# A change to a kernel

A Trainium2 kernel in raw Bass. Each change is traced through the code before it is run; then its result is given, and at the end why.

## The inputs

The reference program's inputs, by name, type and shape:

~~~text
x: float32 [1, 256, 256]
ctx_768: float32 [1, 4096, 192]
L0_xattn_prompt: float32 [1, 64, 256]
L0_xattn_w_prompt: float32 [256, 192]
L0_xattn_w_img: float32 [256, 192]
L0_xattn_w_q: float32 [256, 512]
L0_xattn_w_k: float32 [192, 512]
L0_xattn_w_v: float32 [192, 512]
L0_xattn_w_out: float32 [512, 256]
L0_xattn_b_out: float32 [256]
L0_attn_Wq_down: float32 [256, 1024]
L0_attn_Wk_down: float32 [256, 1024]
L0_attn_Wv_down: float32 [256, 1024]
L0_attn_Wq_up_c: float32 [64, 8]
L0_attn_Wq_up_e: float32 [64, 8]
L0_attn_Wk_up_c: float32 [64, 8]
L0_attn_Wk_up_e: float32 [64, 8]
L0_attn_Wv_up: float32 [64, 16]
L0_attn_Wc: float32 [256, 256]
L0_ffn_gate_w: float32 [256, 8]
L0_ffn_base_wgu: float32 [256, 1408]
L0_ffn_base_wd: float32 [704, 256]
L0_ffn_exp_wgu: float32 [8, 256, 1408]
L0_ffn_exp_wd: float32 [8, 704, 256]
~~~

## The kernel

This version passes the check below. Parts that the changes do not touch are left out, as marked.

~~~python
import math
from contextlib import ExitStack
import numpy as np
import concourse.bass as bass
from concourse import mybir
F32 = mybir.dt.float32
F32R = mybir.dt.float32r
ALU = mybir.AluOpType
ACT = mybir.ActivationFunctionType
AX_X = mybir.AxisListType.X
P = 128
T, C = 256, 256
TT, CC = T // P, C // P
D_CTX = 192
REST = D_CTX - P
N_CTX, N_PROMPT = 4096, 64
KEYS = N_CTX + N_PROMPT + T
JT = (KEYS + P - 1) // P
CHUNK = 512
NCH = (KEYS + CHUNK - 1) // CHUNK
XH, XD = 8, 64
PAIRS = XH // 2
AH, AL, AD = 16, 64, 16
AG = AH // 4
WPAD = C + 16
E, I = 8, 704
IFULL, ITAIL = I // P, I % P
ICH = IFULL + 1
EPS = 1e-5
NEG = -1e30
def keys_of(c):
    return min(CHUNK, KEYS - c * CHUNK)
def tiles_of(c):
    return range(4 * c, min(4 * c + 4, JT))
def rows_of(jt):
    return min(P, KEYS - jt * P)
def place(p, c):
    return p * NCH + (c if p == 0 else (c + 1) % NCH)
RAW = ((0, 1), (1, 2), (2, 4), (4, 6), (6, 8))
KEYS_AT = {0: NCH - 1} | {4 * c + 3: c for c in range(NCH - 1)}
LOOKS_AT = {}
# ... lines 42 to 45 left out
LAG = 3
VG = [(_jt, min(_jt + 2, JT)) for _jt in range(0, JT, 2)]
def values_at(n):
    g, odd = divmod(n - JT - LAG - 2, 2)
    return g if not odd and 0 <= g < len(VG) else None
def rope_tables():
    half = AD // 2
# ... lines 53 to 57 left out
    for r in range(4):
# ... lines 59 to 61 left out
        tab[swapped, :T] = sin.T * np.tile(np.float32([-1, 1]), half // 2)[:, None]
# ... lines 63 to 66 left out
def perceiver(nc, x, ctxT, promptT, w_prompt, w_img, w_q, w_k, w_v, w_out, b_out, wdT, ups, w_c,
              gate_w, base_wgu, base_wd, exp_wgu, exp_wd, rope, out):
    with ExitStack() as stack:
        sem_of = {}
        def sem(name):
            sem_of[name] = stack.enter_context(nc.semaphore(name))
            return sem_of[name]
        top = [0]
        def at(name, shape, dt, offset=None):
            size = int(np.prod(shape[1:])) * 4
            if offset is None:
                offset = base + top[0]
                top[0] += (size + 31) // 32 * 32
            return nc.alloc_sbuf_tensor_at(name, shape, dt, offset=offset)
        def psum(name):
            return stack.enter_context(nc.psum_tensor(name, [P, 512], F32))
        base = (nc.sbuf_base + 31) // 32 * 32
        ks_at = base + top[0]
        ks = at("ks", [P, 2, N_CTX], F32R)
        v_at = base + top[0]
        v = at("v", [P, JT, 4 * XD], F32)
        c_at = base + top[0]
        c1h = at("c1h", [P, KEYS], F32R)
        c1l = at("c1l", [P, KEYS], F32R)
        cr = at("cr", [P, KEYS], F32R)
        ks8 = at("ks8", [P, 2, 2, KEYS - N_CTX], F32R)
        qs_at = base + top[0]
        qh = at("qh", [P, XH, T], F32R)
        ql = at("ql", [P, XH, T], F32R)
        wk1h, wk1l, wkrh, wkrl = (at(n, [P, 512], F32R) for n in ("wk1h", "wk1l", "wkrh", "wkrl"))
        wv_at = base + top[0]
        wv1h, wv1l, wvrh, wvrl = (at(n, [P, 512], F32R) for n in ("wv1h", "wv1l", "wvrh", "wvrl"))
        weff = {n: at("weff_" + n, [P, CC, AH * 32], F32) for n in ("q", "k")}
        weff["v"] = at("weff_v", [P, CC, C], F32)
        ident_at = base + top[0]
        ident = at("ident", [P, P], F32)
        mask = at("mask", [P, 2 * P], F32)
        ones = at("ones", [P, P], F32)
        onesr = at("onesr", [P, P], F32R)
        gsel = at("gsel", [P, XD], F32)
        RING = 8
        ering_at = base + top[0]
        ering = at("ering", [P, RING, 512], F32)
        mb_at = base + top[0]
        mb = at("mb", [P, 2, 512], F32)
        xn = at("xn", [P, TT, C], F32, mb_at)
        xnT = at("xnT", [P, CC, T], F32, mb_at + TT * C * 4)
        diag = at("diag", [P, 512], F32R)
        den = at("den", [P, 512], F32)
        pvs = at("pvs", [P, T], F32)
        rden = at("rden", [P, T], F32)
        ot_at = base + top[0]
        ot = at("ot", [P, PAIRS, T], F32)
        xs = at("xs", [P, TT, C], F32)
        bb = at("bb", [P, C], F32)
        mx = at("mx", [P, 4, NCH], F32)
        m4 = at("m4", [P, 2, 4], F32)
        st = at("st", [P, TT, 6], F32)
        ag = at("ag", [P, TT, 2], F32)
        sd = at("sd", [P, TT], F32)
        rs = at("rs", [P, TT], F32)
        epst = at("epst", [P, 1], F32)
        spare = at("spare", [P, 1], F32)
        iota8 = at("iota8", [P, E], F32)
        gatew = at("gatew", [P, CC, E], F32)
        bdq = at("bdq", [P, 2, 32], F32)
        bdk = at("bdk", [P, 2, 32], F32)
        bdv = at("bdv", [P, 2, AD], F32)
        assert base + top[0] <= nc.sbuf_usable_end, (base + top[0], nc.sbuf_usable_end)
        wdt_s = at("wdt_s", [P, 3, 8, C], F32, ering_at)
        assert ering_at + 3 * 8 * C * 4 <= ot_at
        stage = [ks_at]
        def staged(name, shape):
            stage[0] += int(np.prod(shape[1:])) * 4
            assert stage[0] <= v_at
            return at(name, shape, F32, stage[0] - int(np.prod(shape[1:])) * 4)
        wq = staged("wq", [P, CC, XH * XD])
        xn0 = staged("xn0", [P, TT, C])
        wraw = staged("wraw", [P, 4, 512])
        wimg = at("wimg", [P, CC, D_CTX], F32, v_at + 8 * 2 * CHUNK * 4)
        wprm = at("wprm", [P, CC, D_CTX], F32, v_at + 8 * 2 * CHUNK * 4 + CC * D_CTX * 4)
        assert 8 * 2 * CHUNK * 4 + 2 * CC * D_CTX * 4 <= JT * 4 * XD * 4
        xnT0 = at("xnT0", [P, CC, T], F32, ot_at)
        prm = at("prm", [P, CC, N_PROMPT], F32, ot_at + CC * T * 4)
        assert CC * (T + N_PROMPT) <= PAIRS * T
        wout = at("wout", [P, PAIRS, C], F32, wv_at)
        raw = at("raw", [P, 8, 2, CHUNK], F32, v_at)
        SLOT = (CC * 2 * I + ICH * C) * 4
        s2_at = ks_at + 4 * SLOT
        assert c_at <= s2_at and s2_at + (3 * 2048 + AH * 3 * P) * 4 <= qs_at
        s2 = at("s2", [P, 3, 2048], F32, s2_at)
        pt = at("pt", [P, AH, 3 * P], F32, s2_at + 3 * 2048 * 4)
# ... lines 159 to 163 left out
        identr = at("identr", [P, P], F32R, qs_at + 30208)
        q2m = at("q2m", [P, 4, AG, T], F32, ering_at)
        v2 = at("v2", [P, TT, WPAD], F32, qs_at + 16384)
        wc = at("wc", [P, AG, C], F32, qs_at + 18560)
# ... lines 168 to 175 left out
        NSLOT = 4
# ... lines 177 to 180 left out
        def expert_buffer(name, shape, dt=F32R):
            ffn[0] += int(np.prod(shape[1:])) * 4
            assert ffn[0] <= ident_at
            return at(name, shape, dt, ffn[0] - int(np.prod(shape[1:])) * 4)
# ... lines 185 to 212 left out
        bank = [psum(f"bank{i}") for i in range(8)]
        ST, PJ, PR, PV, DEN = bank[0:3], bank[3], bank[4:6], bank[6], bank[7]
        XT = PR
        x_in, wdt_in, up_in, qw_in, cw_in, kw_in, vw_in, misc_in = (sem(n) for n in (
            "x_in", "wdt_in", "up_in", "qw_in", "cw_in", "kw_in", "vw_in", "misc_in"))
# ... lines 218 to 222 left out
        const_ready, bd_zero, bd_ready = sem("const_ready"), sem("bd_zero"), sem("bd_ready")
        fold_done, fold_out = sem("fold_done"), sem("fold_out")
        ln_ready, sd_ready, xn_ready, xt_done, xt_ready = (
            sem("ln_ready"), sem("sd_ready"), sem("xn_ready"), sem("xt_done"), sem("xt_ready"))
        dchain = sem("dchain")
# ... lines 228 to 230 left out
        chi, c1lo, c1lo8, crlo = sem("chi"), sem("c1lo"), sem("c1lo8"), sem("crlo")
# ... lines 232 to 239 left out
        den_out, pv_out, db_done, ot_ready = sem("den_out"), sem("pv_out"), sem("db_done"), sem("ot_ready")
        xo_done, xb_ready = sem("xo_done"), sem("xb_ready")
        kb_done, k2_ready = sem("kb_done"), sem("k2_ready")
        qk_done, qk_ready, v2_done, v2_ready = sem("qk_done"), sem("qk_ready"), sem("v2_done"), sem("v2_ready")
        s2_done, nb2_ready, p2_ready = sem("s2_done"), sem("nb2_ready"), sem("p2_ready")
        q2_ready, q2m_zero, q2m_ready, mask_ready = sem("q2_ready"), sem("q2m_zero"), sem("q2m_ready"), sem("mask_ready")
        rdx_ready, rt_done, rt_ready = sem("rdx_ready"), sem("rt_done"), sem("rt_ready")
        tp_done, tpa, tpd = sem("tp_done"), sem("tpa"), sem("tpd")
        y2_done, y2_ready, o2_done = sem("y2_done"), sem("y2_ready"), sem("o2_done")
        lg_done, ex_ready, ng_ready, cw_ready = sem("lg_done"), sem("ex_ready"), sem("ng_ready"), sem("cw_ready")
        gu_done, sg_ready, hid_ready, yd_done, acc_ready = (
            sem("gu_done"), sem("sg_ready"), sem("hid_ready"), sem("yd_done"), sem("acc_ready"))
        xh_ready, xl_ready, xt1_ready = sem("xh_ready"), sem("xl_ready"), sem("xt1_ready")
        guh, gul, wdh, wdl = sem("guh"), sem("gul"), sem("wdh"), sem("wdl")
        block = stack.enter_context(nc.Block())
        st_at, st_free = {}, []
        def takes(what, release, count):
            st_at[what] = len(st_free)
            st_free.append((release, count))
        for g in range(len(VG)):
            takes(("values", 0, g), vp_out, g + 1)
        for i in range(3):
            takes(("fold", i), fold_out, i + 1)
        for n in range(PAIRS * JT):
            takes(("scores", n), mid_ready, n + 1)
            if values_at(n) is not None:
                takes(("values", 1, values_at(n)), vp_out, len(VG) + values_at(n) + 1)
            if n % JT == LAG + 1 and n > JT:
                takes(("den", n // JT - 1), dsp_ready, n // JT)
        takes(("den", PAIRS - 1), ot_ready, PAIRS)
        def st_bank(*what):
            return ST[st_at[what] % 3]
        def key_cols(p, h, rows, lo, hi):
            if lo >= N_CTX:
                return ks8[rows, p % 2, h, lo - N_CTX:hi - N_CTX]
            return ks[rows, h, lo:hi]
        QP = (PV, DEN)
        def of_head(q, i, h):
            return q[:, 4 * i:4 * i + 4, :].rearrange("p (a two) t -> p a two t", two=2)[:, :, h, :]
        def quads(n):
            return n // JT * ((JT + 3) // 4) + n % JT // 4 + 1
        ALL = slice(0, P)
        LOOK_ORDER = [(c, k) for j in sorted(LOOKS_AT) for c, k in LOOKS_AT[j]]
        def looked(p, c, k):
            return 4 * NCH * p + (4 * c + k if p == 0 else LOOK_ORDER.index((c, k)))
        def expert(e):
            return (base_wgu, base_wd) if e == 0 else (exp_wgu[e - 1], exp_wd[e - 1])
        def GU(n):
            return bank[n % 6]
        def Y(e, tt):
            return bank[6 + (e + (tt if e == E else 0)) % 2][:, tt * C:(tt + 1) * C]
        def gate_up_pieces(e, main, tail):
            raw = wgu[e % NSLOT]
            return ((raw[:, :, 0:2 * P], main[e % 2][:, :, 0:2 * P]),
                    (raw[:, :, 2 * P:IFULL * P], main[e % 2][:, :, 2 * P:IFULL * P]),
                    (raw[:, :, IFULL * P:I], tail[e % 2][:, :, :]))
        def pt_dst(i):
            return pt[:, :, :].rearrange("p h k -> p (h k)")[:, 512 * i:512 * i + 512]
        @block.sync
        def _(sp):
            sp.dma_start(xs[:, :, :], x.rearrange("(t p) c -> p t c", p=P)).then_inc(x_in, 16)
            sp.dma_start(wq[:, :, :], w_q.rearrange("(a p) n -> p a n", p=P)).then_inc(qw_in, 16)
            def context_in(i):
                a, b = RAW[i]
                for part in range(2):
                    rows = P if part == 0 else REST
                    sp.dma_start(raw[0:rows, a:b, part, :],
                                 ctxT[part * P:part * P + rows, a * CHUNK:b * CHUNK].rearrange(
                                     "p (c k) -> p c k", k=CHUNK)).then_inc(raw_in[i], 16)
            def key_value_weights(i, w, arrived):
                sp.dma_start(wraw[:, 2 * i, :], w[0:P, :]).then_inc(arrived, 16)
                for half in range(2):
                    sp.dma_start(wraw[64 * half:64 * half + REST, 2 * i + 1, :], w[P:D_CTX, :]).then_inc(arrived, 16)
# ... lines 313 to 322 left out
            for h in range(2):
# ... lines 324 to 326 left out
                for n, bd in ((0, bdq), (1, bdk)):
                    sp.dma_start(bd[rows, h, 0:8], ups[2 * n]).then_inc(up_in, 16)
                    sp.dma_start(bd[rows, h, 8:16], ups[2 * n + 1]).then_inc(up_in, 16)
                sp.dma_start(bdv[rows, h, :], ups[4]).then_inc(up_in, 16)
            for n in range(3):
                sp.dma_start(wdt_s[:, n, :, :], wdT[n].rearrange("(k p) c -> p k c", p=P)).then_inc(wdt_in, 16)
            sp.dma_start(bb[:, :], b_out.rearrange("(a c) -> a c", a=1).broadcast_to([P, C])).then_inc(misc_in, 16)
            sp.dma_start(gatew[:, :, :], gate_w.rearrange("(a p) e -> p a e", p=P)).then_inc(misc_in, 16)
            sp.wait_ge(vp_out, 2 * len(VG))
            sp.dma_start(wout[:, :, :], w_out.rearrange("(a p) c -> p a c", p=P)).then_inc(wout_in, 16)
            for e in range(E + 1):
                s = e % NSLOT
# ... lines 339 to 355 left out
        def _(pool):
            pool.memset(ident[:], 0.0).then_inc(const_ready, 1)
            pool.memset(mask[:], 0.0).then_inc(const_ready, 1)
            pool.memset(ones[:], 1.0).then_inc(const_ready, 1)
# ... lines 360 to 388 left out
        CONST = 6 + E
        @block.scalar
        def _(act):
            def ln_root(n):
                for tt in range(TT):
                    act.wait_ge(ln_ready, TT * n + tt + 1)
                    act.activation(sd[:, tt:tt + 1], ag[:, tt, 1:2], ACT.Sqrt, bias=epst[:, 0:1]).then_inc(sd_ready, 1)
            def load_table(function):
                act.activation(spare[:, :], epst[:, :], function)
            def xt_copy(n, ct, xnT):
                act.wait_ge(xt_done, CC * n + ct + 1)
                act.activation(xnT[:, ct, :], XT[ct][:, 0:T], ACT.Copy).then_inc(xt_ready, 1)
            act.wait_ge(const_ready, CONST)
            ln_root(0)
            xt_copy(0, 0, xnT0)
            xt_copy(0, 1, xnT0)
            def weights_hi(i):
                act.wait_ge((kw_in, vw_in)[i], 48)
                for k, w in enumerate(((wk1h, wkrh), (wv1h, wvrh))[i]):
                    act.activation(w[:, :], wraw[:, 2 * i + k, :], ACT.Copy).then_inc(whi, 1)
            def queries_hi(i):
                act.wait_ge(qp_done, i + 1)
                for h in range(2):
                    for half in range(2):
                        rows, to = slice(64 * h, 64 * h + 64), slice(64 * half, 64 * half + 64)
                        act.activation(of_head(qh, i, h)[to], QP[i][rows, :].rearrange("p (a t) -> p a t", a=2),
                                       ACT.Copy).then_inc(qh_ready, 1)
            def context_hi(c):
                cols = slice(c * CHUNK, c * CHUNK + keys_of(c))
                if c < NCH - 1:
                    act.wait_ge(raw_in[[a <= c < b for a, b in RAW].index(True)], 32)
                    first, rest = raw[:, c, 0, :], raw[0:REST, c, 1, :]
                else:
                    act.wait_ge(xc_done, 1)
                    first, rest = PV[:, 0:keys_of(c)], DEN[0:REST, 0:keys_of(c)]
                act.activation(c1h[:, cols], first, ACT.Copy).then_inc(chi, 1)
                act.activation(cr[0:REST, cols], rest, ACT.Copy).then_inc(chi, 1)
            weights_hi(0)
            queries_hi(0)
            context_hi(0)
            weights_hi(1)
            def values_out(half, g):
                a, b = VG[g]
                act.wait_ge(vp_done, half * len(VG) + g + 1)
                if half == 0:
                    c = min(a // 4, NCH - 2)
                    act.wait_ge(crlo, c + 1)
                    act.wait_ge(c1lo, c + 1)
                ps = st_bank("values", half, g)
                r = rows_of(b - 1)
                act.activation(v[0:r, a:b, :], ps[0:r, 0:256 * (b - a)].rearrange("p (j d) -> p j d", d=4 * XD),
                               ACT.Copy).then_inc(vp_out, 1)
            def keys_hi(p, c, h):
                w = keys_of(c)
                rows = slice(64 * h, 64 * h + 64)
                act.wait_ge(kp_done, place(p, c) + 1)
                act.activation(key_cols(p, h, rows, c * CHUNK, c * CHUNK + w), PJ[rows, 0:w], ACT.Copy).then_inc(khi, 1)
            def mb_copy(p):
                act.wait_ge(mb_done, p + 1)
                if p >= 2:
                    act.wait_ge(mid_ready, JT * (p - 1))
                act.activation(mb[:, p % 2, :], PR[0][:, :], ACT.Copy).then_inc(mb_ready, 1)
            for c in range(NCH):
                if c + 1 < NCH:
                    context_hi(c + 1)
                if c == 1:
                    queries_hi(1)
                keys_hi(0, c, 0)
                keys_hi(0, c, 1)
                for g in range(2 * c, min(2 * c + 2, len(VG))):
                    values_out(0, g)
            for i, (nm, ct) in enumerate((("q", 0), ("q", 1), ("k", 0), ("k", 1))):
                ps = st_bank("fold", i) if i < 3 else PV
                act.wait_ge(fold_done, i + 1)
                act.activation(weff[nm][:, ct, :], ps[:, :], ACT.Copy).then_inc(fold_out, 1)
            act.wait_ge(fold_done, 5)
            act.activation(weff["v"][:, :, 0:C], DEN[:, :].rearrange("p (a m) -> p a m", a=CC), ACT.Copy).then_inc(fold_out, 1)
            mb_copy(0)
            def exp_tile(n):
                r = rows_of(n % JT)
                act.wait_ge(mid_ready, n + 1)
                e = ering[0:r, n % RING, :]
                act.activation(e, e, ACT.Exp, scale=XD ** -0.5).then_inc(e_ready, 1)
            def sums_out(p):
                act.wait_ge(pv_done, JT * (p + 1))
                if p:
                    act.wait_ge(ot_ready, p)
                act.activation(pvs[:, :], PV[:, 0:T], ACT.Copy).then_inc(pv_out, 1)
            for n in range(PAIRS * JT):
                p, j = divmod(n, JT)
                ahead = p + 1 < PAIRS
                if j == 0 and p:
# ... lines 481 to 493 left out
                if j == LAG + 1 and p:
                    act.wait_ge(db_done, p)
                    act.activation(rden[:, :], st_bank("den", p - 1)[:, 0:T], ACT.Copy).then_inc(dsp_ready, 1)
            sums_out(PAIRS - 1)
            def gate_up_hi(e, k):
                if k == 0:
                    act.wait_ge(ffn_in[e % NSLOT], 64 * (e // NSLOT + 1))
                    if e >= 2:
                        act.wait_ge(gu_done, ICH * (e - 1))
                raw, part = gate_up_pieces(e, gu_h, gt_h)[k]
                act.activation(part, raw, ACT.Copy).then_inc(guh, 1)
            load_table(ACT.Sqrt)
            act.wait_ge(pv_done, PAIRS * JT)
            for m, src in ((mask4[:, :, :], mask[:, P:2 * P].rearrange("p (a k) -> p a k", a=1).broadcast_to([P, 4, P])),
                           (mask2[:, :, :], mask[:, :].rearrange("p (a k) -> p a k", a=1).broadcast_to([P, 2, 2 * P])),
                           (identr[:, :], ident[:, :])):
                act.activation(m, src, ACT.Copy).then_inc(mask_ready, 1)
            ln_root(1)
            xt_copy(1, 0, xnT)
            load_table(ACT.Exp)
            for i in range(2):
                act.wait_ge(kb_done, i + 1)
                act.activation(k2[:, 2 * i:2 * i + 2, :], bank[5 + i][:, :].rearrange("p (g t) -> p g t", g=2),
                               ACT.Copy).then_inc(k2_ready, 1)
            act.wait_ge(qk_ready, 4)
            act.wait_ge(q2m_zero, 4)
            for r in (1, 3):
                act.activation(q2m[32 * r:32 * r + 32, r, :, :], q2[32 * r:32 * r + 32, :, :], ACT.Copy).then_inc(q2m_ready, 1)
            act.wait_ge(v2_done, 1)
            act.activation(v2[:, :, 0:C], bank[4][:, :].rearrange("p (t c) -> p t c", t=TT), ACT.Copy).then_inc(v2_ready, 1)
            for b in range(12):
                heads, w = heads_of(b)
# ... lines 526 to 532 left out
            for i in TP_BY_ACT:
                act.wait_ge(tp_done, i + 1)
                act.activation(pt_dst(i), bank[TP_BANK[i]][:, :], ACT.Copy).then_inc(tpa, 1)
            gate_up_hi(0, 0)
            gate_up_hi(0, 1)
            for half in range(2):
                act.wait_ge(rt_done, half + 1)
                act.activation(rt2[:, 2 * half:2 * half + 2, :], bank[2 + half][:, :].rearrange("p (g t) -> p g t", g=2),
                               ACT.Copy).then_inc(rt_ready, 1)
            load_table(ACT.Sqrt)
            gate_up_hi(0, 2)
            ln_root(2)
            for ct in range(CC):
                act.wait_ge(xt_done, 2 * CC + ct + 1)
                act.activation(xh[:, ct, :], XT[ct][:, 0:T], ACT.Copy).then_inc(xh_ready, 1)
            load_table(ACT.Silu)
            for ct in range(CC):
                act.wait_ge(xl_ready, ct + 1)
                xt_copy(2, ct, xnT)
            for e in range(E + 1):
                for i in range(ICH):
# ... lines 554 to 561 left out
                    if i == (3 if e < E else 0):
                        if e >= 2:
                            act.wait_ge(yd_done, TT * (e - 1))
                        act.activation(wd_h[e % 2][:, :, :], wd[e % NSLOT][:, :, :], ACT.Copy).then_inc(wdh, 1)
                    if e == 1 and i == 4:
                        act.wait_ge(ng_ready, 1)
# ... lines 568 to 570 left out
        def _(dve):
            chain = [0]
            def link(ins):
                chain[0] += 1
                ins.then_inc(dchain, 1)
                dve.wait_ge(dchain, chain[0])
            def layernorm(n, src, xn, added=None, added_done=None):
                for tt in range(TT):
                    if added:
                        dve.wait_ge(added_done, tt + 1)
                        link(dve.tensor_tensor(src[:, tt, :], added[tt][:, 0:C], src[:, tt, :], ALU.add))
                    link(dve.bn_stats(st[:, tt, :], src[:, tt, :]))
                    dve.bn_aggr(ag[:, tt, :], st[:, tt, :]).then_inc(ln_ready, 1)
                for tt in range(TT):
                    dve.wait_ge(sd_ready, TT * n + tt + 1)
                    link(dve.reciprocal(rs[:, tt:tt + 1], sd[:, tt:tt + 1]))
                    dve.tensor_scalar(xn[:, tt, :], src[:, tt, :], ag[:, tt, 0:1], rs[:, tt:tt + 1],
                                      ALU.subtract, ALU.mult).then_inc(xn_ready, 1)
            for bd in (bdq, bdk, bdv):
                dve.memset(bd[:], 0.0).then_inc(bd_zero, 1)
            link(dve.memset(gsel[:, :], 0.0))
            for r in range(4):
# ... lines 593 to 595 left out
            def weights_lo(i):
                for k, (w, h) in enumerate((((wk1l, wk1h), (wkrl, wkrh)), ((wv1l, wv1h), (wvrl, wvrh)))[i]):
                    dve.wait_ge(whi, 2 * i + k + 1)
                    dve.tensor_tensor(w[:, :], wraw[:, 2 * i + k, :], h[:, :].bitcast(F32), ALU.subtract).then_inc(wlo, 1)
            def queries_lo(i, k):
                h, half = divmod(k, 2)
                rows, to = slice(64 * h, 64 * h + 64), slice(64 * half, 64 * half + 64)
                dve.wait_ge(qh_ready, 4 * i + 4)
                dve.tensor_tensor(of_head(ql, i, h)[to], QP[i][rows, :].rearrange("p (a t) -> p a t", a=2),
                                  of_head(qh, i, h)[rows].bitcast(F32), ALU.subtract).then_inc(ql_ready, 1)
            def context_lo(c):
                w = keys_of(c)
                cols = slice(c * CHUNK, c * CHUNK + w)
                dve.wait_ge(chi, 2 * c + 2)
                rest = raw[0:REST, c, 1, :] if c < NCH - 1 else DEN[0:REST, 0:w]
                dve.tensor_tensor(cr[REST:P, cols], rest, cr[0:REST, cols].bitcast(F32), ALU.subtract).then_inc(crlo, 1)
                if c == NCH - 1:
                    dve.tensor_tensor(c1l[:, cols], PV[:, 0:w], c1h[:, cols].bitcast(F32), ALU.subtract).then_inc(c1lo8, 1)
            weights_lo(0)
            context_lo(0)
            weights_lo(1)
            def keys_lo(p, c, h):
                w = keys_of(c)
                rows, other = slice(64 * h, 64 * h + 64), slice(64 - 64 * h, 128 - 64 * h)
                lo, hi = c * CHUNK, c * CHUNK + w
                dve.wait_ge(khi, 2 * place(p, c) + h + 1)
                dve.tensor_tensor(key_cols(p, h, other, lo, hi), PJ[rows, 0:w],
                                  key_cols(p, h, rows, lo, hi).bitcast(F32), ALU.subtract).then_inc(klo, 1)
            def look_max(p, c, k):
                dve.wait_ge(pr_done, looked(p, c, k) + 1)
                dve.tensor_reduce(mx[:, k, c:c + 1], PR[k % 2][:, 0:keys_of(c)], AX_X, ALU.max).then_inc(pr_max, 1)
            def pair_max(p):
                dve.wait_ge(pr_max, 4 * NCH * (p + 1))
                link(dve.tensor_reduce(m4[:, p % 2, :], mx[:, :, :], AX_X, ALU.max))
                if p:
                    dve.wait_ge(mb_done, p)
                else:
                    dve.wait_ge(fold_done, 5)
                for k in range(4):
                    dve.tensor_scalar(diag[:, k * P:(k + 1) * P], ident[:, :], m4[:, p % 2, k:k + 1], None,
                                      ALU.mult).then_inc(dg_ready, 1)
            def up_projections():
                dve.wait_ge(const_ready, CONST)
                dve.wait_ge(up_in, 16 * 10)
                for bd in (bdq, bdk):
                    for k in range(2):
                        dst = bd[:, :, 16:24].rearrange("p h (m two) -> p h m two", two=2)
                        src = bd[:, :, 8:16].rearrange("p h (m two) -> p h m two", two=2)
                        dve.tensor_copy(dst[:, :, :, k], src[:, :, :, 1 - k]).then_inc(bd_ready, 1)
                dve.tensor_copy(onesr[:, :], ones[:, :]).then_inc(gsel_ready, 1)
            for c in range(NCH):
                if c + 1 < NCH:
                    context_lo(c + 1)
                if c < 2:
                    for k in range(2 * c, 2 * c + 2):
                        queries_lo(0, k)
                elif c < 6:
                    queries_lo(1, c - 2)
                keys_lo(0, c, 0)
                keys_lo(0, c, 1)
                if c >= 1:
                    for k in range(4):
                        look_max(0, c - 1, k)
            up_projections()
            for k in range(4):
                look_max(0, NCH - 1, k)
            pair_max(0)
            dve.wait_ge(misc_in, 32)
            dve.wait_ge(xn_ready, TT)
            for tt in range(TT):
                link(dve.tensor_tensor(xs[:, tt, :], xs[:, tt, :], bb[:, :], ALU.add))
            def sub_tile(n):
                p, jt = divmod(n, JT)
                r = rows_of(jt)
                dve.wait_ge(st_done, n + 1)
                if jt == 0:
                    dve.wait_ge(mb_ready, p + 1)
                if n >= RING:
                    dve.wait_ge(quad_done, quads(n - RING))
                dve.tensor_tensor(ering[0:r, n % RING, :], st_bank("scores", n)[0:r, :], mb[0:r, p % 2, :],
                                  ALU.subtract).then_inc(mid_ready, 1)
            def den_copy(p):
                dve.wait_ge(quad_done, quads(JT * (p + 1) - 1))
                if p:
                    dve.wait_ge(db_done, p)
                dve.tensor_copy(den[:, :], DEN[:, :]).then_inc(den_out, 1)
            def invert(p, part):
                if part == 0:
                    dve.wait_ge(dsp_ready, p + 1)
                q = slice(part * T // 4, (part + 1) * T // 4)
                ins = dve.reciprocal(rden[:, q], rden[:, q])
                if part < 3:
                    ins.then_inc(rden_ready, 1)
                else:
                    link(ins)
                    dve.wait_ge(rden_ready, 3 * (p + 1))
                    dve.wait_ge(pv_out, p + 1)
                    dve.tensor_tensor(ot[:, p, :], pvs[:, :], rden[:, :], ALU.mult).then_inc(ot_ready, 1)
            def normalise_last():
                p = PAIRS - 1
                dve.wait_ge(db_done, p + 1)
                for tt in range(TT):
                    q = slice(tt * P, (tt + 1) * P)
                    link(dve.reciprocal(rden[:, q], st_bank("den", p)[:, q]))
                    if tt == 0:
                        dve.wait_ge(pv_out, p + 1)
                    dve.tensor_tensor(ot[:, p, q], pvs[:, q], rden[:, q], ALU.mult).then_inc(ot_ready, 1)
            for n in range(PAIRS * JT):
                p, j = divmod(n, JT)
                sub_tile(n)
                if p + 1 < PAIRS:
                    if j in (1, 2):
                        keys_lo(p + 1, NCH - 1, j - 1)
                    if j and j % 4 == 0:
                        keys_lo(p + 1, j // 4 - 1, 0)
                    if j == 32 or (j > 4 and j % 4 == 1 and j < 32):
                        keys_lo(p + 1, (j - 1) // 4 - 1 if j < 32 else NCH - 2, 1)
                    for c, k in LOOKS_AT.get(j, ()):
                        look_max(p + 1, c, k)
                if j == LAG - 1 and p:
                    den_copy(p - 1)
                if p and LAG + 2 <= j < LAG + 6:
                    invert(p - 1, j - LAG - 2)
                if j == JT - 1 and p + 1 < PAIRS:
                    pair_max(p + 1)
            den_copy(PAIRS - 1)
            normalise_last()
            layernorm(1, xs, xn, added=(PJ, bank[0]), added_done=xo_done)
            dve.wait_ge(xt_done, 2 * CC)
            dve.tensor_copy(xnT[:, 1, :], XT[1][:, 0:T]).then_inc(xt1_ready, 1)
            dve.wait_ge(tab_in, 16)
            for i in range(4):
                dve.wait_ge(qk_done, i + 1)
                table = tab[:, 0:T].rearrange("p (g t) -> p g t", g=1).broadcast_to([P, 2, T])
                dve.tensor_tensor((kb if i < 2 else q2)[:, 2 * (i % 2):2 * (i % 2) + 2, :],
                                  bank[i][:, :].rearrange("p (g t) -> p g t", g=2), table, ALU.mult).then_inc(qk_ready, 1)
            dve.wait_ge(qk_ready, 4)
            dve.wait_ge(q2m_zero, 4)
            for r in (0, 2):
                dve.tensor_copy(q2m[32 * r:32 * r + 32, r, :, :], q2[32 * r:32 * r + 32, :, :]).then_inc(q2_ready, 1)
            def gate_up_lo(e, k):
                dve.wait_ge(guh, 3 * e + k + 1)
                if k == 0 and e >= 2:
                    dve.wait_ge(gu_done, ICH * (e - 1))
                raw, part = gate_up_pieces(e, gu_l, gt_l)[k]
                dve.tensor_tensor(part, raw, gate_up_pieces(e, gu_h, gt_h)[k][1].bitcast(F32),
                                  ALU.subtract).then_inc(gul, 1)
            def bank_maxima(b):
                heads, w = heads_of(b)
                o, n = first_of(b), len(heads)
                dve.wait_ge(s2_done, b + 1)
                link(dve.tensor_reduce(mx2[:, o:o + n], bank[S2_BANK[b]][:, :].rearrange("p (h k) -> p h k", k=w), AX_X, ALU.max))
                dve.tensor_scalar(nb2[:, o:o + n], mx2[:, o:o + n], -AD ** -0.5, None, ALU.mult).then_inc(nb2_ready, 1)
            def transposed_out(i):
                dve.wait_ge(tp_done, i + 1)
                dve.tensor_copy(pt_dst(i), bank[TP_BANK[i]][:, :]).then_inc(tpd, 1)
            def reciprocals(rd):
                dve.wait_ge(p2_ready, 4 * rd + 4)
                o, n, qt, g0 = ((0, 4, 0, 0), (16, 2, 1, 0), (24, 2, 1, 2))[rd]
                link(dve.reciprocal(rd2[:, o:o + 4 * n], dn2[:, o:o + 4 * n]))
                for g in range(n):
                    src = rd2[:, o:o + 4 * n].rearrange("p (r g a) -> p g r a", r=4, a=1)[:, g, :, :].broadcast_to([P, 4, 32])
                    dve.tensor_copy(rdx[:, qt, g0 + g, :, :], src).then_inc(rdx_ready, 1)
# ... lines 759 to 779 left out
            def router_logits():
                dve.wait_ge(lg_done, 1)
                link(dve.tensor_copy(lg[:, :, :], bank[7][:, 0:TT * E].rearrange("p (t e) -> p t e", t=TT)))
                for tt in range(TT):
                    link(dve.max(t8[:, tt, :], lg[:, tt, :]))
                dve.tensor_scalar(ng[:, :], t8[:, :, 0], -1.0, None, ALU.mult).then_inc(ng_ready, 1)
# ... lines 786 to 817 left out
            def add_expert(e):
                if e:
                    dve.wait_ge(acc_ready, TT * e)
                for tt in range(TT):
                    dve.wait_ge(yd_done, TT * e + (tt + 1 if e == E else TT))
                    y = Y(e, tt)
                    if e == 0:
                        dve.tensor_tensor(acc[:, tt, :], y, xs[:, tt, :], ALU.add).then_inc(acc_ready, 1)
                    else:
                        dve.scalar_tensor_tensor(out=acc[:, tt, :], in0=y, scalar=cw[:, tt, e - 1:e],
                                                 in1=acc[:, tt, :], op0=ALU.mult, op1=ALU.add).then_inc(acc_ready, 1)
# ... lines 829 to 842 left out
        def _(pe):
            mm = pe.matmul
            def transposed(n, xn):
                for tt in range(TT):
                    pe.wait_ge(xn_ready, TT * n + tt + 1)
                    for ct in range(CC):
                        ins = pe.transpose(XT[ct][:, tt * P:(tt + 1) * P], xn[:, tt, ct * P:(ct + 1) * P], ident[:, :])
                        if tt == TT - 1:
                            ins.then_inc(xt_done, 1)
# ... lines 852 to 861 left out
            def last_context():
                pe.wait_ge(ql_ready, 8)
                pe.wait_ge(cw_in, 48)
                for ps, lo, n in ((PV, 0, P), (DEN, P, REST)):
                    for o, w, rhs, width in ((0, wprm, prm, N_PROMPT), (N_PROMPT, wimg, xnT0, T)):
                        for ct in range(CC):
                            ins = mm(ps[0:n, o:o + width], w[:, ct, lo:lo + n], rhs[:, ct, :],
                                     start=(ct == 0), stop=(ct == CC - 1))
                ins.then_inc(xc_done, 1)
            def st_wait(*what):
                i = st_at[what]
                if i >= 3:
                    pe.wait_ge(*st_free[i - 3])
            def values(half, g):
                a, b = VG[g]
                st_wait("values", half, g)
                ps = st_bank("values", half, g)
                cols = slice(half * 4 * XD, (half + 1) * 4 * XD)
                for jt in range(a, b):
# ... lines 881 to 883 left out
                    terms = ((c1h, wv1h), (c1h, wv1l), (c1l, wv1h), (cr, wvrh), (cr, wvrl))
                    for t, (s, w) in enumerate(terms):
                        ins = mm(o, s[:, keys], w[:, cols], start=(t == 0), stop=(t == len(terms) - 1))
                ins.then_inc(vp_done, 1)
            def keys(p, c):
                w = keys_of(c)
                chunk = slice(c * CHUNK, c * CHUNK + w)
                cols = slice(p * P, (p + 1) * P)
                if place(p, c):
                    pe.wait_ge(khi, 2 * place(p, c))
                    pe.wait_ge(klo, 2 * place(p, c))
                terms = ((wk1h, c1h), (wk1h, c1l), (wk1l, c1h), (wkrh, cr), (wkrl, cr))
                for t, (s, m) in enumerate(terms):
                    ins = mm(PJ[:, 0:w], s[:, cols], m[:, chunk], start=(t == 0), stop=(t == len(terms) - 1))
                ins.then_inc(kp_done, 1)
            def look(p, c, k):
                h, qt = divmod(k, 2)
                i = looked(p, c, k)
                pe.wait_ge(khi, 2 * place(p, c) + h + 1)
                pe.wait_ge(klo, 2 * place(p, c) + h + 1)
                if i >= 2:
                    pe.wait_ge(pr_max, i - 1)
                if p and i == 4 * NCH * p:
                    pe.wait_ge(mb_ready, p)
                mm(PR[k % 2][:, 0:keys_of(c)], qh[:, 2 * p + h, qt * P:(qt + 1) * P],
                   key_cols(p, h, ALL, c * CHUNK, c * CHUNK + keys_of(c)), start=True, stop=True).then_inc(pr_done, 1)
            def spread_max(p):
                pe.wait_ge(dg_ready, 4 * (p + 1))
                mm(PR[0][:, :], onesr[:, :], diag[:, :], start=True, stop=True).then_inc(mb_done, 1)
            def fold():
                pe.wait_ge(bd_ready, 4)
                pe.wait_ge(wdt_in, 48)
                for w, bd in ((0, bdq), (1, bdk)):
                    for ct in range(CC):
                        i = 2 * w + ct
                        if i < 3:
                            st_wait("fold", i)
                        else:
                            pe.wait_ge(c1lo8, 1)
                        ps = st_bank("fold", i) if i < 3 else PV
                        for k in range(8):
                            ins = mm(ps[:, 64 * k:64 * k + 64], wdt_s[:, w, k, ct * P:(ct + 1) * P],
                                     bd[:, :, :].rearrange("p h d -> p (h d)"), start=True, stop=True)
                        ins.then_inc(fold_done, 1)
                for ct in range(CC):
                    for k in range(8):
                        ins = mm(DEN[:, ct * C + 32 * k:ct * C + 32 * k + 32], wdt_s[:, 2, k, ct * P:(ct + 1) * P],
                                 bdv[:, :, :].rearrange("p h d -> p (h d)"), start=True, stop=True)
                ins.then_inc(fold_done, 1)
            pe.wait_ge(wlo, 2)
            for c in range(NCH):
                if c == NCH - 2:
                    last_context()
                pe.wait_ge(crlo, c + 1)
                if c < NCH - 1:
                    pe.wait_ge(c1lo, c + 1)
                else:
                    pe.wait_ge(c1lo8, 1)
                keys(0, c)
                if c == 0:
                    pe.wait_ge(wlo, 4)
                else:
                    if c == 1:
                        pe.wait_ge(qh_ready, 4)
                    look(0, c - 1, 0)
                values(0, 2 * c)
                if c >= 1:
                    look(0, c - 1, 1)
                if 2 * c + 1 < len(VG):
                    values(0, 2 * c + 1)
                if c >= 1:
                    look(0, c - 1, 2)
                    look(0, c - 1, 3)
            pe.wait_ge(gsel_ready, 5)
            fold()
            for k in range(4):
                look(0, NCH - 1, k)
            spread_max(0)
            pe.wait_ge(vp_out, len(VG))
            pe.wait_ge(fold_out, 5)
            def scores(n):
                p, jt = divmod(n, JT)
                r = rows_of(jt)
                st_wait("scores", n)
                for h in range(2):
                    o = st_bank("scores", n)[0:r, h * T:(h + 1) * T]
                    kt = key_cols(p, h, ALL, jt * P, jt * P + r)
                    mm(o, kt, qh[:, 2 * p + h, :], start=True, stop=False)
                    ins = mm(o, kt, ql[:, 2 * p + h, :], start=False, stop=True)
                ins.then_inc(st_done, 1)
            def attend(n):
                p, jt = divmod(n, JT)
                r = rows_of(jt)
                pe.wait_ge(e_ready, n + 1)
                if jt == 0 and p:
# ... lines 979 to 982 left out
                for h in range(2):
                    d0 = (p % 2) * P + h * XD
                    ins = mm(PV[64 * h:64 * h + 64, 0:T], v[0:r, jt, d0:d0 + XD], e[:, h * T:(h + 1) * T],
                             start=(jt == 0), stop=(jt == JT - 1))
                ins.then_inc(pv_done, 1)
# ... lines 988 to 995 left out
            def spread_den(p):
                st_wait("den", p)
                pe.wait_ge(den_out, p + 1)
                for h in range(2):
                    ins = mm(st_bank("den", p)[64 * h:64 * h + 64, 0:T], gsel[:, :], den[:, h * T:(h + 1) * T],
                             start=True, stop=True)
                ins.then_inc(db_done, 1)
            for n in range(PAIRS * JT):
                p, j = divmod(n, JT)
                scores(n)
                if values_at(n) is not None:
# ... lines 1007 to 1010 left out
                    if j in KEYS_AT:
                        keys(p + 1, KEYS_AT[j])
                    for c, k in LOOKS_AT.get(j, ()):
                        look(p + 1, c, k)
                if j == 0 and p:
                    spread_max(p)
                if n >= LAG:
                    attend(n - LAG)
            for n in range(PAIRS * JT - LAG, PAIRS * JT):
                attend(n)
            spread_den(PAIRS - 1)
            pe.wait_ge(wout_in, 16)
            for tt in range(TT):
                for p in range(PAIRS):
                    pe.wait_ge(ot_ready, p + 1 if p + 1 < PAIRS else PAIRS + tt)
                    ins = mm((PJ, bank[0])[tt][:, 0:C], ot[:, p, tt * P:(tt + 1) * P], wout[:, p, :],
                             start=(p == 0), stop=(p == PAIRS - 1))
                ins.then_inc(xo_done, 1)
            transposed(1, xn)
            pe.wait_ge(xt_ready, CC + 1)
            pe.wait_ge(xt1_ready, 1)
            for i, (nm, g0) in enumerate((("k", 0), ("k", 2), ("q", 0), ("q", 2))):
                for g in (g0, g0 + 1):
                    for ct in range(CC):
                        ins = mm(bank[i][:, (g - g0) * T:(g - g0 + 1) * T], weff[nm][:, ct, g * P:(g + 1) * P], xnT[:, ct, :],
                                 start=(ct == 0), stop=(ct == CC - 1))
                ins.then_inc(qk_done, 1)
            for i in range(2):
                pe.wait_ge(qk_ready, i + 1)
                mm(bank[5 + i][:, :], tab[:, T:T + P], kb[:, 2 * i:2 * i + 2, :].rearrange("p g t -> p (g t)"),
                   start=True, stop=True).then_inc(kb_done, 1)
            for tt in range(TT):
                for ct in range(CC):
                    ins = mm(bank[4][:, tt * C:(tt + 1) * C], xnT[:, ct, tt * P:(tt + 1) * P], weff["v"][:, ct, 0:C],
                             start=(ct == 0), stop=(ct == CC - 1))
            ins.then_inc(v2_done, 1)
# ... lines 1047 to 1049 left out
            for b in range(12):
                heads, w = heads_of(b)
                r, qt = b % 4, 0 if b < 4 else 1
                if b < 4:
                    pe.wait_ge(*((q2_ready, r // 2 + 1) if r % 2 == 0 else (q2m_ready, r // 2 + 1)))
                elif b < 8:
                    pe.wait_ge(v2_ready, 1)
                else:
# ... lines 1058 to 1065 left out
            def copied_out(b):
                by_act = sum(i <= b for i in TP_BY_ACT)
                if by_act:
                    pe.wait_ge(tpa, by_act)
                pe.wait_ge(tpd, b + 1 - by_act)
            def transpose_bank(b):
                pe.wait_ge(p2_ready, (b if b >= 4 else b + 4) + 1)
                if 4 <= b < 8:
                    pe.wait_ge(p2_ready, b + 4 + 1)
                if b >= 8:
                    copied_out(b - 8)
                for i in range(4):
                    ins = pe.transpose(bank[TP_BANK[b]][:, i * P:(i + 1) * P],
                                       s2[:, b // 4, (b % 4) * 512 + i * P:(b % 4) * 512 + (i + 1) * P], ident[:, :])
                ins.then_inc(tp_done, 1)
            def spread_reciprocals(half):
                pe.wait_ge(rdx_ready, (6, 8)[half])
                for g in (2 * half, 2 * half + 1):
                    for qt in range(TT):
                        ins = mm(bank[2 + half][:, (g % 2) * T + qt * P:(g % 2) * T + (qt + 1) * P],
                                 rdx[:, qt, g, :, :].rearrange("p r a -> p (r a)"), ident[:, :], start=True, stop=True)
                ins.then_inc(rt_done, 1)
# ... lines 1088 to 1178 left out
TP_BY_ACT = (3, 5, 7, 9, 11)
TP_BANK = [4 + b for b in range(4)] + [b for b in range(4)] + [4 + b for b in range(4)]
def heads_of(b):
    gs, w = (((0, 1, 2, 3), P), ((0, 1), 2 * P), ((2, 3), 2 * P))[b // 4]
    return [4 * g + b % 4 for g in gs], w
def first_of(b):
    return (0, 16, 24)[b // 4] + (b % 4) * len(heads_of(b)[0])
BLOCK_AT = {}
# ... lines 1187 to 1190 left out
def kernel(**inputs):
# ... lines 1192 to 1209 left out
    ap = {k: nc.dram_tensor(k, a.shape, F32, kind="ExternalInput").ap() for k, a in arrays.items()}
    out = nc.dram_tensor("out", (T, C), F32, kind="ExternalOutput").ap()
# ... lines 1212 to 1217 left out
~~~

## The check

Each version is built for the chip and then run in the instruction-level simulator with its race detector on. The run must end, and the outputs must be finite and agree with the reference within bounds. A version can fail by a data race, a semaphore race, a deadlock, NaN or inf, wrong values, a read of memory that it has not written, or a refusal by the build. The simulator fills memory that was never written with NaN and refuses most reads of bytes that still belong to an earlier tile.

## Change 1, to the kernel above

~~~diff
--- before.py
+++ after.py
@@ -111,10 +111,11 @@
         mb = at("mb", [P, 2, 512], F32)
         xn = at("xn", [P, TT, C], F32, mb_at)
         xnT = at("xnT", [P, CC, T], F32, mb_at + TT * C * 4)
-        diag = at("diag", [P, 512], F32R)
         den = at("den", [P, 512], F32)
         pvs = at("pvs", [P, T], F32)
         rden = at("rden", [P, T], F32)
+        diag_at = base + top[0]
+        diag = at("diag", [P, 512], F32R)
         ot_at = base + top[0]
         ot = at("ot", [P, PAIRS, T], F32)
         xs = at("xs", [P, TT, C], F32)
@@ -134,7 +135,7 @@
         bdv = at("bdv", [P, 2, AD], F32)
         assert base + top[0] <= nc.sbuf_usable_end, (base + top[0], nc.sbuf_usable_end)
         wdt_s = at("wdt_s", [P, 3, 8, C], F32, ering_at)
-        assert ering_at + 3 * 8 * C * 4 <= ot_at
+        assert ering_at + 3 * 8 * C * 4 <= diag_at
         stage = [ks_at]
         def staged(name, shape):
             stage[0] += int(np.prod(shape[1:])) * 4
@@ -258,7 +259,7 @@
             st_free.append((release, count))
         for g in range(len(VG)):
             takes(("values", 0, g), vp_out, g + 1)
-        for i in range(3):
+        for i in range(10):
             takes(("fold", i), fold_out, i + 1)
         for n in range(PAIRS * JT):
             takes(("scores", n), mid_ready, n + 1)
@@ -457,12 +458,15 @@
                 keys_hi(0, c, 1)
                 for g in range(2 * c, min(2 * c + 2, len(VG))):
                     values_out(0, g)
-            for i, (nm, ct) in enumerate((("q", 0), ("q", 1), ("k", 0), ("k", 1))):
-                ps = st_bank("fold", i) if i < 3 else PV
+            for i in range(5):
+                w, half = divmod(i, 2)
                 act.wait_ge(fold_done, i + 1)
-                act.activation(weff[nm][:, ct, :], ps[:, :], ACT.Copy).then_inc(fold_out, 1)
-            act.wait_ge(fold_done, 5)
-            act.activation(weff["v"][:, :, 0:C], DEN[:, :].rearrange("p (a m) -> p a m", a=CC), ACT.Copy).then_inc(fold_out, 1)
+                act.activation(wdt_s[:, w, 2 * half:2 * half + 2, :], st_bank("fold", i)[:, :].rearrange("p (g c) -> p g c", g=2),
+                               ACT.Copy).then_inc(fold_out, 1)
+            for i, dst in enumerate((weff["q"][:, 0, :], weff["q"][:, 1, :], weff["k"][:, 0, :], weff["k"][:, 1, :],
+                                     weff["v"][:, :, :].rearrange("p a c -> p (a c)"))):
+                act.wait_ge(fold_done, 5 + i + 1)
+                act.activation(dst, st_bank("fold", 5 + i)[:, :], ACT.Copy).then_inc(fold_out, 1)
             mb_copy(0)
             def exp_tile(n):
                 r = rows_of(n % JT)
@@ -629,8 +633,6 @@
                 link(dve.tensor_reduce(m4[:, p % 2, :], mx[:, :, :], AX_X, ALU.max))
                 if p:
                     dve.wait_ge(mb_done, p)
-                else:
-                    dve.wait_ge(fold_done, 5)
                 for k in range(4):
                     dve.tensor_scalar(diag[:, k * P:(k + 1) * P], ident[:, :], m4[:, p % 2, k:k + 1], None,
                                       ALU.mult).then_inc(dg_ready, 1)
@@ -651,12 +653,15 @@
                         queries_lo(0, k)
                 elif c < 6:
                     queries_lo(1, c - 2)
+                elif c == 6:
+                    up_projections()
+                if c >= 1:
+                    look_max(0, c - 1, 0)
                 keys_lo(0, c, 0)
                 keys_lo(0, c, 1)
                 if c >= 1:
-                    for k in range(4):
+                    for k in range(1, 4):
                         look_max(0, c - 1, k)
-            up_projections()
             for k in range(4):
                 look_max(0, NCH - 1, k)
             pair_max(0)
@@ -670,6 +675,8 @@
                 dve.wait_ge(st_done, n + 1)
                 if jt == 0:
                     dve.wait_ge(mb_ready, p + 1)
+                if n == 0:
+                    dve.wait_ge(fold_done, 10)
                 if n >= RING:
                     dve.wait_ge(quad_done, quads(n - RING))
                 dve.tensor_tensor(ering[0:r, n % RING, :], st_bank("scores", n)[0:r, :], mb[0:r, p % 2, :],
@@ -720,7 +727,7 @@
                     pair_max(p + 1)
             den_copy(PAIRS - 1)
             normalise_last()
-            layernorm(1, xs, xn, added=(PJ, bank[0]), added_done=xo_done)
+            layernorm(1, xs, xn, added=(PJ, DEN), added_done=xo_done)
             dve.wait_ge(xt_done, 2 * CC)
             dve.tensor_copy(xnT[:, 1, :], XT[1][:, 0:T]).then_inc(xt1_ready, 1)
             dve.wait_ge(tab_in, 16)
@@ -910,25 +917,27 @@
             def spread_max(p):
                 pe.wait_ge(dg_ready, 4 * (p + 1))
                 mm(PR[0][:, :], onesr[:, :], diag[:, :], start=True, stop=True).then_inc(mb_done, 1)
-            def fold():
-                pe.wait_ge(bd_ready, 4)
-                pe.wait_ge(wdt_in, 48)
-                for w, bd in ((0, bdq), (1, bdk)):
-                    for ct in range(CC):
-                        i = 2 * w + ct
-                        if i < 3:
-                            st_wait("fold", i)
-                        else:
-                            pe.wait_ge(c1lo8, 1)
-                        ps = st_bank("fold", i) if i < 3 else PV
-                        for k in range(8):
-                            ins = mm(ps[:, 64 * k:64 * k + 64], wdt_s[:, w, k, ct * P:(ct + 1) * P],
-                                     bd[:, :, :].rearrange("p h d -> p (h d)"), start=True, stop=True)
-                        ins.then_inc(fold_done, 1)
-                for ct in range(CC):
+            def fold(i):
+                if i == 0:
+                    pe.wait_ge(bd_ready, 4)
+                    pe.wait_ge(wdt_in, 48)
+                st_wait("fold", i)
+                ps = st_bank("fold", i)
+                if i < 4:
+                    w, half = divmod(i, 2)
+                    for k in range(4 * half, 4 * half + 4):
+                        o = ps[64 * (k % 2):64 * (k % 2) + 64, (k // 2 % 2) * C:(k // 2 % 2 + 1) * C]
+                        ins = mm(o, (bdq, bdk)[w][:, :, :].rearrange("p h d -> p (h d)"), wdt_s[:, w, k, :], start=True, stop=True)
+                elif i == 4:
                     for k in range(8):
-                        ins = mm(DEN[:, ct * C + 32 * k:ct * C + 32 * k + 32], wdt_s[:, 2, k, ct * P:(ct + 1) * P],
-                                 bdv[:, :, :].rearrange("p h d -> p (h d)"), start=True, stop=True)
+                        o = ps[32 * (k % 4):32 * (k % 4) + 32, (k // 4) * C:(k // 4 + 1) * C]
+                        ins = mm(o, bdv[:, :, :].rearrange("p h d -> p (h d)"), wdt_s[:, 2, k, :], start=True, stop=True)
+                else:
+                    w, ct = divmod(i - 5, 2)
+                    pe.wait_ge(fold_out, (2, 2, 4, 4, 5)[i - 5])
+                    for b in range(4):
+                        g, c = (b, ct) if i < 9 else (b % 2, b // 2)
+                        ins = pe.transpose(ps[:, b * P:(b + 1) * P], wdt_s[:, w, g, c * P:(c + 1) * P], ident[:, :])
                 ins.then_inc(fold_done, 1)
             pe.wait_ge(wlo, 2)
             for c in range(NCH):
@@ -955,12 +964,15 @@
                     look(0, c - 1, 2)
                     look(0, c - 1, 3)
             pe.wait_ge(gsel_ready, 5)
-            fold()
             for k in range(4):
                 look(0, NCH - 1, k)
+                fold(k)
+            fold(4)
             spread_max(0)
+            for i in range(5, 10):
+                fold(i)
             pe.wait_ge(vp_out, len(VG))
-            pe.wait_ge(fold_out, 5)
+            pe.wait_ge(fold_out, 10)
             def scores(n):
                 p, jt = divmod(n, JT)
                 r = rows_of(jt)
@@ -1023,7 +1035,7 @@
             for tt in range(TT):
                 for p in range(PAIRS):
                     pe.wait_ge(ot_ready, p + 1 if p + 1 < PAIRS else PAIRS + tt)
-                    ins = mm((PJ, bank[0])[tt][:, 0:C], ot[:, p, tt * P:(tt + 1) * P], wout[:, p, :],
+                    ins = mm((PJ, DEN)[tt][:, 0:C], ot[:, p, tt * P:(tt + 1) * P], wout[:, p, :],
                              start=(p == 0), stop=(p == PAIRS - 1))
                 ins.then_inc(xo_done, 1)
             transposed(1, xn)
~~~

### Trace

**Step 1, the hunks in order.**
- `diag` moves behind `rden`; `diag_at` is new.
- The assert on `wdt_s` now ends at `diag_at`.
- `takes(("fold", i))` goes from 3 to 10 entries, so every later ST bank shifts.
- ACT copies five first-stage results into `wdt_s`, then five transposed results into `weff`.
- `pair_max(0)` loses `wait_ge(fold_done, 5)`.
- DVE runs `up_projections()` at c == 6, and the k = 0 look goes before `keys_lo`.
- `sub_tile(0)` gains `wait_ge(fold_done, 10)`.
- `layernorm(1)` reads `(PJ, DEN)`.
- PE `fold(i)` is rewritten: five matmul groups with bd stationary, five transpose groups.
- PE interleaves folds with looks, places `spread_max(0)` between folds 4 and 5, and waits `fold_out` 10.
- The output projection for tt = 1 writes DEN.

**Step 2, layout bytes.** `wdt_s` is 3·8·256·4 = 24576. From `ering_at`: ering 16384, mb 4096, den 2048, pvs 1024, rden 1024, sum 24576. So `ering_at + 24576 == diag_at` and the assert holds with equality. The sum of all tensors is unchanged. `diag` is outside `wdt_s`, and ends at `ot_at` where `xnT0` begins.

**Step 3, does the removed wait in `pair_max(0)` leave diag exposed?** That wait kept diag off the bytes of `wdt_s`, which no longer contain it. The value needs only m4 (linked) and ident. Closed by the layout in step 2.

**Step 4, first-stage values and shapes.** Key counts: KEYS 4416, JT 35, NCH 9, 18 groups in VG. For i < 4, lhsT is bd [128, 64], rhs `wdt_s[:, w, k, :]` [128, 256], output 64 x 256 at partition 64·(k%2), columns 256·(k//2%2). k = 0..3 fills all 128 x 512. Row 64·(k%2)+hd of block g = k//2 is old column 64k+hd. For i = 4, M = 32 at partitions 0, 32, 64, 96, eight k fill the bank, and index 128·(k//4)+32·(k%4)+hd = 32k+hd. Those start partitions are the legal column tiles in the Trainium skill's TensorE page, and K is the full 128, so no differing row tiles share a bank. Each element is written once with `start=True`, which clears bits and not data.

**Step 5, copies back into `wdt_s`: is an unread operand overwritten?** Copy 0 writes [0, 0:2] after `fold_done` 1; fold 0 read k 0..3 and fold 1 reads k 4..7. Copy 1 writes [0, 2:4] after 2, also read only by fold 0. Copies 2 and 3 repeat that in w = 1. Copy 4 (`divmod(4, 2)` = (2, 0)) writes [2, 0:2] after `fold_done` 5, when fold 4 has read all eight k. No overlap with pending reads.

**Step 6, transposes.** i = 5..8: w, ct = (0,0),(0,1),(1,0),(1,1), with g = b, giving `weff[nm][:, ct, 128b+row]`, width 512 = AH·32. i = 9: w = 2, g = b%2, c = b//2, column 128b = 256c+128g, which matches "p (a c)". Waits `(2, 2, 4, 4, 5)[i - 5]` cover copies {0,1}, {0,1}, {2,3}, {2,3}, {4}. The ACT outputs are fp32, and ident is fp32.

**Step 7, bank rotation.** Fold i has ST index 18+i. Folds 0, 1, 2 wait `vp_out` 16, 17, 18; fold i ≥ 3 waits `fold_out` i-2. Fold 3 needs 1, fold 4 needs 2, fold 5 needs 3, fold 9 needs 7. ACT produces those in the same order, each after `fold_done` i+1. scores(0) is index 28 and waits `fold_out` 8, and 10 was already awaited. The PE never writes a bank that ACT still reads.

**Step 8, deadlock in the tail?** PE: look 0, fold 0, look 1, fold 1, look 2, fold 2, look 3, fold 3, fold 4, `spread_max(0)`. ACT reaches the copies after `values_out(0, 17)`, which needs earlier PE work, and `crlo` 8 and `c1lo` 8, which PE itself waited for at c = 7. `spread_max(0)` needs `dg_ready` 4, from `pair_max(0)`, from the 36 looks, all issued before it. ACT waits `fold_done` 6 meanwhile without holding anything DVE needs. `mb_copy(0)` follows `fold_done` 10, and PE reaches fold 9 without `mb_ready`. No cycle.

**Step 9, mb overlaps `wdt_s[:, 2, 0:2]` (bytes 16384..18432).** Fold 9 reads these. ACT waited for `fold_done` 10 before `mb_copy(0)`, so the read is over. DVE's ering write waits for `fold_done` 10, and fold 9 itself followed `fold_out` 7, so the ACT writes to the ering bytes are ordered too. den comes after `sub_tile(0)` on DVE; pvs and rden are written first by ACT after its fold copies.

**Step 10, DVE reorder.** At iteration c, `look_max(0, c-1, 0)` needs PE past `keys(0, c)`. That needs `crlo` c+1 (DVE iteration c-1), `klo` 2c (iteration c-1), and prior looks with `pr_max` at most 4(c-2)+2, all given. c = 1: `qh_ready` 4 comes from ACT before the loop. c = 7: `context_lo(8)` needs `xc_done`, from PE's `last_context()`, after `ql_ready` 8, finished at c = 5, and looks of chunk 5, finished at c = 6. c = 8: `c1lo8` came at c = 7. PE does not need `keys_lo(0, c)` before that look.

**Step 11, `up_projections` at c = 6.** It waits `CONST`, already needed by ACT at its start, and `up_in` 160. Part of the sync queue is left out; the printed part shows the raw chunks in eight separate slots and no dependence on late DVE work. `bd_ready` reaches 4 and `gsel_ready` still totals 5 on the printed PE wait.

**Step 12, removed `c1lo8` wait before PV.** PV is no longer a fold target. The next PV and DEN writes are the attention ones; PE already waited for `c1lo8` at c = 8, and DVE's read there followed `chi` 18, so ACT's reads are over.

**Step 13, last den bank.** Index 18+10+140+18+3 = 189, mod 3 = 0: bank 0. `normalise_last` reads bank 0 while PE projects, so the projection goes to DEN. PE waited `den_out` 4 in `spread_den(3)`, so DEN's last copy is done. Bank 0 is next written by the q/k projection, after `ot_ready` 5, which follows both linked reciprocals. DVE's DEN reads are covered by the `xn_ready` waits in `transposed(1, xn)`. The hidden score-bank lines come after that.

**Step 14, weighing.** No fault was found. The riskiest access is reusing `wdt_s[:, 2, 0:2]` as scratch beneath mb, closed by ACT's `wait_ge(fold_done, 5 + i + 1)` at i = 4; next is bank 0 for the last den, closed by the DEN move and `ot_ready`. The residue is in unseen sync and overlay lines. The forecast is a pass.

Verdict before the run: it passes the check (chance of passing: 88 in 100).

### Result

The version passed the check.

## Why change 1 passed

A near version failed with a data race:

~~~text
PsumBankConflict: PSUM bank conflict (core 0): PE WRITE(bank0) and the earlier DVE READ(bank0) both use PSUM bank 0, partitions 0-31, and nothing orders them: the earlier instruction is DVE instruction #443 and engine PE is only synchronized with DVE instructions through #442.
Prior Instruction I-2292 : DVE Reciprocal out=[dt.float32@rden_79_set+128:[[256, 128], [1, 128]]] in=[dt.float32@bank0_set+128:[[512, 128], [1, 128]]]  update:S[dchain]++1
[cut]
~~~

From that version to this one:

~~~diff
--- before.py
+++ after.py
@@ -728,5 +728,5 @@
             den_copy(PAIRS - 1)
             normalise_last()
-            layernorm(1, xs, xn, added=(PJ, bank[0]), added_done=xo_done)
+            layernorm(1, xs, xn, added=(PJ, DEN), added_done=xo_done)
             dve.wait_ge(xt_done, 2 * CC)
             dve.tensor_copy(xnT[:, 1, :], XT[1][:, 0:T]).then_inc(xt1_ready, 1)
@@ -1036,5 +1036,5 @@
                 for p in range(PAIRS):
                     pe.wait_ge(ot_ready, p + 1 if p + 1 < PAIRS else PAIRS + tt)
-                    ins = mm((PJ, bank[0])[tt][:, 0:C], ot[:, p, tt * P:(tt + 1) * P], wout[:, p, :],
+                    ins = mm((PJ, DEN)[tt][:, 0:C], ot[:, p, tt * P:(tt + 1) * P], wout[:, p, :],
                              start=(p == 0), stop=(p == PAIRS - 1))
                 ins.then_inc(xo_done, 1)
~~~

The likeliest break is the last `("den", PAIRS - 1)` bank. With `for i in range(10)` its index is 18 + 10 + 140 + 18 + 3 = 189, so `st_bank` gives `bank[0]`. In the kernel before the change it was 182, which gives `bank[2]`, so projecting into `bank[0]` did not touch it.

`normalise_last` reads that bank in two halves. PE starts the tt = 1 group with p = 0, which waits only for `ot_ready` 1. The wait for `PAIRS + tt` = 5 comes at p = 3, after three matmuls. So the first write is covered only by `ot_ready` 4, from the tt = 0 multiply.

The near version's message fits this. The unordered read is the Reciprocal of `bank0_set+128`, DVE #443, and PE is synchronized only through #442. The PE instruction is not named in the part shown; it is likely the p = 0 matmul of tt = 1.

Here the group goes to `DEN`. The last DVE read of that bank before the projection is `den_copy(PAIRS - 1)`, and `spread_den` waits for it with `pe.wait_ge(den_out, p + 1)`. `layernorm` reads `(PJ, DEN)` to match.

The Trainium skill's PSUM page states the rule: two engines must not use one bank and quadrant at once, even at different columns.

On a chip. No chip run of this version is shown, and a pass in the simulator leaves that open.

The trace in hindsight. The forecast was right, and step 13 decided it: index 189, bank 0, the move to `DEN`, and the `den_out` wait. The near version's message confirms the bank count.

Step 9 is false in one place: "mb overlaps `wdt_s[:, 2, 0:2]` (bytes 16384..18432)". All of `mb` is 4096 bytes, 16384 to 20480, over `wdt_s[:, 2, 0:4]`; the quoted range is its slot 0, the one `mb_copy(0)` writes. The closing wait covers both slots.

Step 11 rested on sync-queue lines partly left out, and step 13 left the later score-bank lines unseen. The pass settles both for the simulator.

To carry over. When a change adds turns to a rotating PSUM bank sequence, recompute the bank of each later user, and compare the last ones with any fixed bank written next. Check the first matmul of that group, since a wait placed before its last matmul does not protect the bank from the earlier ones.
